# A change to a kernel

A Trainium2 kernel in raw Bass. Each change is traced through the code before it is run; then its result is given, and at the end why.

## The inputs

From the reference program:

~~~python
kernel_name = 'mk_adj_resnorm_d2_adj_r2_bc81e4'
_drawn_inputs = setup_inputs
def setup_inputs(seed: int=0):
    np.random.seed(seed)
    _w = jnp.asarray
    def _rec_inputs():
        import jax
        import jax.numpy as jnp
        _gk = jax.random.key(seed)
        x = -0.0005207 + 1.001 * jax.random.normal(jax.random.fold_in(_gk, 1), (8192, 128), jnp.float32)
        _a = jax.random.bernoulli(jax.random.fold_in(_gk, 2), 0.00195312, (8192, 8192))
        _a = jnp.logical_or(_a, jnp.swapaxes(_a, -1, -2))
        _a = jnp.logical_or(_a, jnp.eye(8192, dtype=bool))
        adj = _a.astype(jnp.int32)
        return (x, adj)
    x, adj = _rec_inputs()
    def _L0_gnn_setup():
        import jax, jax.numpy as jnp
        import numpy as np
        N = 4096
        D_IN = 128
        D_OUT = 128
        NEG_INF = -9000000000000000.0
        key = jax.random.key(seed)
        k1, k2, k3, k4 = jax.random.split(key, 4)
        node_features = jax.random.normal(k1, (N, D_IN), dtype=jnp.float32)
        adjacency_matrix = jax.random.randint(k2, (N, N), 0, 2, dtype=jnp.int32)
        W = jax.random.normal(k3, (D_OUT, D_IN), dtype=jnp.float32) / np.sqrt(D_IN)
        b_W = jnp.zeros((D_OUT,), dtype=jnp.float32)
        a_vec = jax.random.normal(k4, (2 * D_OUT,), dtype=jnp.float32) / np.sqrt(2 * D_OUT)
        b_a = jnp.zeros((1,), dtype=jnp.float32)
        return {'node_features': node_features, 'adjacency_matrix': adjacency_matrix, 'W': W, 'b_W': b_W, 'a_vec': a_vec, 'b_a': b_a}
    _L0_gnn_all = _L0_gnn_setup()
    _L0_gnn_in = {k: v for k, v in _L0_gnn_all.items() if k in ('W', 'b_W', 'a_vec', 'b_a')}
    del _L0_gnn_all
    def _L1_gnn_setup():
        import jax, jax.numpy as jnp
        import numpy as np
        N, IN_DIM, OUT_DIM = (4096, 128, 128)
        NEG_INF = -1000000000.0
        key = jax.random.key(seed)
        k1, k2, k3, k4 = jax.random.split(key, 4)
        X = jax.random.normal(k1, (N, IN_DIM), dtype=jnp.float32)
        A = jax.random.randint(k2, (N, N), 0, 2).astype(jnp.int32)
        W_fc = jax.random.normal(k3, (IN_DIM, OUT_DIM), dtype=jnp.float32) * (1.0 / np.sqrt(IN_DIM))
        b_fc = jnp.zeros((OUT_DIM,), dtype=jnp.float32)
        w_att = jax.random.normal(k4, (2 * OUT_DIM,), dtype=jnp.float32) * (1.0 / np.sqrt(2 * OUT_DIM))
        b_att = jnp.zeros((), dtype=jnp.float32)
        return {'X': X, 'A': A, 'W_fc': W_fc, 'b_fc': b_fc, 'w_att': w_att, 'b_att': b_att}
    _L1_gnn_all = _L1_gnn_setup()
    _L1_gnn_in = {k: v for k, v in _L1_gnn_all.items() if k in ('W_fc', 'b_fc', 'w_att', 'b_att')}
    del _L1_gnn_all
    return {'x': x, 'adj': adj, 'L0_gnn_W': _L0_gnn_in['W'], 'L0_gnn_b_W': _L0_gnn_in['b_W'], 'L0_gnn_a_vec': _L0_gnn_in['a_vec'], 'L0_gnn_b_a': _L0_gnn_in['b_a'], 'L1_gnn_W_fc': _L1_gnn_in['W_fc'], 'L1_gnn_b_fc': _L1_gnn_in['b_fc'], 'L1_gnn_w_att': _L1_gnn_in['w_att'], 'L1_gnn_b_att': _L1_gnn_in['b_att']}
def setup_inputs(seed=0):
    import zlib
    import numpy as np
    out = dict(_drawn_inputs(seed))
    spreads = {'L0_gnn_b_W': (0.0, 0.1), 'L1_gnn_b_fc': (0.0, 0.1)}
    factors = {}
    for name, (base, spread) in spreads.items():
        noise = np.random.default_rng([zlib.crc32(name.encode()), seed]).standard_normal(out[name].shape)
        drawn = base * np.exp(spread * noise) if base else spread * noise
        out[name] = jnp.asarray(drawn.astype(out[name].dtype))
    for name, factor in factors.items():
        out[name] = (out[name] * factor).astype(out[name].dtype)
    return out
~~~

## The kernel

This version passes the check below. Parts that the changes do not touch are left out, as marked.

~~~python
def build_two_layer_gat(nc, x, adj, w0, w0t, b0_col, b0, a12, ba, w1, b1, watt, packer, eye, out):
    import concourse.bass as bass
    from concourse import mybir
    from contextlib import ExitStack
    dt = mybir.dt
    F32, F16, F8 = dt.float32, dt.float16, dt.float8e4
    FLAG = dt.float8e3
    U8, U16, U32, I8, I32 = dt.uint8, dt.uint16, dt.uint32, dt.int8, dt.int32
    ALU, ACT, AX = mybir.AluOpType, mybir.ActivationFunctionType, mybir.AxisListType
    MAX = bass.bass_isa.ReduceOp.max
    ds = bass.ds
    P = 128
    N, D = x.shape
    TILES = N // P
    QUARTERS = 4
    CH = N // QUARTERS
    JQ = CH // P
    JH = TILES // 2
    QK = CH // (2 * P)
    WCOLS = CH // 2
    HALF = D + 1
    COLS = 2 * HALF
# ... lines 23 to 25 left out
    GJ = 8
    NG = TILES // GJ
    SLOPE = 0.2
    EPS = 1e-5
    LO = 2.0 ** 11
    TOP = 2.0 ** 25
    MASK = 0x4040
# ... lines 33 to 39 stand in the diff
    x_tiles = x.rearrange("(k p e) d -> e k p d", p=P, e=2)
    out_tiles = out.rearrange("(k p e) d -> e k p d", p=P, e=2)
    words_dram = nc.dram_tensor("words_dram", (TILES, P, WCOLS), U16, kind="Internal").ap()
    xh_dram = nc.dram_tensor("xh_dram", (TILES, P, 2 * D), F32, kind="Internal").ap()
    def row(dram, t):
        return dram[ds(t, 1)].rearrange("o p d -> p (o d)")
# ... lines 46 to 48 left out
    with ctx:
        def sb(name, shape, dtype):
            return ctx.enter_context(nc.sbuf_tensor(name, shape, dtype))
        def pb(name, shape, dtype):
            return ctx.enter_context(nc.psum_tensor(name, shape, dtype))
        def sem(name):
            return ctx.enter_context(nc.semaphore(name))
        s2_row = sb("s2_row", [P, N], F32)
        wts_pos = sb("wts_pos", [P, TILES, COLS], F16)
        wts_neg = sb("wts_neg", [P, TILES, COLS], F16)
        adj_in = sb("adj_in", [P, QUARTERS, CH], I32)
        h1_all = adj_in[:, :, :].rearrange("p q c -> p (q c)").bitcast(F32).rearrange("p (t d) -> p t d", d=D)
        present = sb("present", [P, QUARTERS, CH], U8)
        words_in = present[:, :, :].rearrange("p q c -> p (q c)").bitcast(U16).rearrange(
            "p (s w) -> p s w", w=WCOLS)
        edges = sb("edges", [P, QUARTERS, CH], U8)
        codes = sb("codes", [P, 2, CH], U8)
        words = sb("words", [P, 2, QK, P], U16)
# ... lines 67 to 73 left out
        XBUFS = 4
        acc = sb("acc", [P, 2, 2 * COLS], F32)
        early = NG // 2
        under_masks = masks[:, 1].rearrange("p a k i -> p (a k i)").bitcast(F32)
        slots_pos = [scratch[:, n % 2, :] for n in range(NG)]
        low_wts = wts_pos[:, :, :].rearrange("p t c -> p (t c)").bitcast(F32)
        slots_neg = [under_masks[:, n * GJ * D:(n + 1) * GJ * D] for n in range(early)] + [
# ... lines 81 to 88 stand in the diff
        num = scratch[:, 0, 6 * D:6 * D + HALF]
        guarded = sb("guarded", [P, HALF], F32)
        pre = scratch[:, 0, 4 * D:6 * D].rearrange("p (b d) -> p b d", b=2)
        w0_sb = sb("w0_sb", [P, D], F32)
        h_rhs = sb("h_rhs", [P, D + 2], F32)
        b0_row = sb("b0_row", [P, D], F32)
        w1_sb = sb("w1_sb", [P, D], F32)
        eye_sb = sb("eye_sb", [P, P], F32)
        rep = sb("rep", [P, P], F32)
        x1T_sb = rep
        ones = w0_sb
        b1_row = sb("b1_row", [P, D], F32)
        wdst_row = sb("wdst_row", [P, D], F32)
        mean_row = sb("mean_row", [P, HALF], F32)
        hsum = h_rhs[:, 0:D]
        a12_sb = sb("a12_sb", [P, 2], F32)
        b0_sb = sb("b0_sb", [P, 1], F32)
        dn = sb("dn", [P, 2, TILES, 2], F16)
        ba_sb = sb("ba_sb", [P, 1], F32)
        s12 = sb("s12", [P, TILES, 2], F32)
        s_dst = sb("s_dst", [P, TILES], F32)
# ... lines 110 to 113 left out
        alpha = sb("alpha", [P, TILES], F32)
        beta = sb("beta", [P, TILES], F32)
        v = sb("v", [P, 2, TILES], F32)
# ... lines 117 to 123 stand in the diff
        minus_half = sb("minus_half", [P, 1], F32)
        iszero = sb("iszero", [P, 1], F32)
        rden = sb("rden", [P, 2], F32)
# ... lines 127 to 129 left out
        rstd = sb("rstd", [P, 2], F32)
        psum = pb("psum", [P, 8, 512], F32)
# ... lines 132 to 137 stand in the diff
        const_in, eye_in, later_in = sem("const_in"), sem("eye_in"), sem("later_in")
        w0t_in, bias_in, dve_const, branch_half = sem("w0t_in"), sem("bias_in"), sem("dve_const"), sem("branch_half")
        x_in_landed = [sem(f"x_in_landed{k}") for k in range(XSLOTS)]
        small_done, h_rhs_ready = sem("small_done"), sem("h_rhs_ready")
        xT_done, xT_copied = sem("xT_done"), sem("xT_copied")
        h_done, h_added, h_out = sem("h_done"), sem("h_added"), sem("h_out")
        s2_done, s2_copied = sem("s2_done"), sem("s2_copied")
        setup = sem("setup")
        hmax_in, hmax_out = sem("hmax_in"), sem("hmax_out")
        hsum_done, h_summed = sem("hsum_done"), sem("h_summed")
        bias_ready, rows_in, rows_out, exp_out = sem("bias_ready"), sem("rows_in"), sem("rows_out"), sem("exp_out")
        scaled, s12_made = sem("scaled"), sem("s12_made")
# ... lines 150 to 152 left out
        den_step = sem("den_step")
        adj_landed = [sem(f"adj_landed{q}") for q in range(QUARTERS)]
        present_made, signs_made, branch_made = sem("present_made"), sem("signs_made"), sem("branch_made")
        edges_low, edges_high = sem("edges_low"), sem("edges_high")
        pairs_made, codes_made = sem("pairs_made"), sem("codes_made")
        words_turned = [sem("words_turned0"), sem("words_turned1")]
        words_stored = [sem("words_stored0"), sem("words_stored1")]
        shares_done = sem("shares_done")
        masks_made, acc_done, acc_copied = sem("masks_made"), sem("acc_done"), sem("acc_copied")
        x_res_landed = [sem("x_res_landed0"), sem("x_res_landed1")]
        fold, stats_made, veps_made, rstd_made = sem("fold"), sem("stats_made"), sem("veps_made"), sem("rstd_made")
        x1_made, x1T_done, x1T_copied, h1_done = sem("x1_made"), sem("x1T_done"), sem("x1T_copied"), sem("h1_done")
        h1_biased, h1_made, hsum_added = sem("h1_biased"), sem("h1_made"), sem("hsum_added")
# ... lines 166 to 173 stand in the diff
        fold1, stats1, veps1, rstd1, out_made = sem("fold1"), sem("stats1"), sem("veps1"), sem("rstd1"), sem("out_made")
        out_stored = [sem("out_stored0"), sem("out_stored1")]
        act_passed, dve_passed, pe_passed, sp_passed = sem("act_passed"), sem("dve_passed"), sem("pe_passed"), sem("sp_passed")
        block = ctx.enter_context(nc.Block())
        CONSTS = 3
        LATER = 3
        def product(engine, slot, vkind, g, src):
            return engine.tensor_tensor(
                slot.rearrange("p (j d) -> p j d", d=D), src[:, GJ * g:GJ * (g + 1), :],
                vK[:, vkind, GJ * g:GJ * (g + 1)].unsqueeze(2).to_broadcast([P, GJ, D]), ALU.mult)
        def denominator_columns(engine, wts, vkind, g):
            return engine.tensor_copy(wts[:, GJ * g:GJ * (g + 1), :].rearrange("p j (s c) -> p j s c", s=2)[:, :, :, D],
                                      dn[:, vkind, GJ * g:GJ * (g + 1), :])
        def high_half(wts, slot, g, scale):
            return nc.scalar.mul(wts[:, GJ * g:GJ * (g + 1), 0:D], slot.rearrange("p (j d) -> p j d", d=D), scale)
        def low_half(wts, vkind, slot, g):
            denominator_columns(nc.vector, wts, vkind, g)
# ... lines 191 to 203 stand in the diff
            return masks[:, 1 if isinstance(t, int) and t in (2, 3) else 0, b]
        @block.sync
        def _(sp):
            def load_x(c):
                if c >= XSLOTS:
                    sp.wait_ge(xT_done, c - XSLOTS + 1)
# ... lines 210 to 278 left out
            for t in range(1, 5):
                iteration(t)
            with sp.Fori(0, (TILES - 10) // 2) as u:
# ... lines 282 to 289 stand in the diff
                             xh_dram[GJ * g:GJ * (g + 1), :, D:2 * D].rearrange("t p d -> p t d")).then_inc(
                    h1_in[g], 16)
            def load_words(t, b, first=False):
                if not first:
                    sp.wait_ge(any_made, t - 1)
                sp.dma_start(words_in[:, b, :], row(words_dram, t)).then_inc(words_landed[b], 16)
            def load_x1(t, b, first=False):
                if first:
                    sp.wait_ge(fold, STEPS0 * (TILES - 1 + b))
                else:
                    sp.wait_ge(fold1, STEPS1 * (t - 1))
                sp.dma_start(x_res[:, b, :], xh_dram[ds(t, 1), :, 0:D].rearrange(
                    "o p d -> p (o d)")).then_inc(x1_landed[b], 16)
# ... lines 303 to 324 stand in the diff
                for b in range(2):
                    t = 2 * u + b + 2
                    load_words(t + 2, b)
                    load_x1(t, b)
                    store_out(b, u)
            for b in range(2):
                load_x1(TILES - 2 + b, b)
                store_out(b, JH - 2)
# ... lines 333 to 337 left out
        def _(act):
# ... lines 339 to 434 left out
            def iteration(n, u=0, last=False):
                copy_acc(n - 1, u)
                if n == 3:
                    copy_x1T(0)
                if n >= 4:
                    copy_x1T(n - 2, u)
                if not last:
                    make_present(0, n + 3, u)
                    if n == 3:
                        copy_x1T(1)
                    make_present(1, n + 3, u)
                    make_signs(2, n + 3, u)
                    make_present(2, n + 3, u)
                    make_signs(3, n + 3, u)
                    make_present(3, n + 3, u)
            for t in range(1, 5):
                iteration(t)
# ... lines 452 to 487 stand in the diff
            nc.vector.memset(minus_half[:, :], -0.5)
            nc.vector.memset(eps[:, :], EPS)
# ... lines 490 to 492 left out
            nc.vector.tensor_tensor(cst[:, 8:9], small_ps[:, 2:3], ba_sb[:, 0:1], ALU.add).then_inc(h_rhs_ready, 1)
# ... lines 494 to 560 left out
            def step(ins):
                steps[0] += 1
                ins.then_inc(setup, 1)
                dve.wait_ge(setup, steps[0])
# ... lines 565 to 578 left out
            def scales(layer_done):
                step(nc.vector.tensor_scalar(cst[:, 5:6], cst[:, 1:2], 1e-30, None, ALU.max))
                step(nc.vector.tensor_scalar(cst[:, 5:6].bitcast(I32), cst[:, 5:6].bitcast(I32), 0x7F800000,
                                             None, ALU.bitwise_and))
                step(nc.vector.reciprocal(cst[:, 6:7], cst[:, 5:6]))
                nc.vector.tensor_scalar(cst[:, 8:9], cst[:, 6:7], 1.0 / N, None, ALU.mult)
                step(nc.vector.tensor_scalar(cst[:, 7:8], cst[:, 6:7], TOP, None, ALU.mult))
            def scaled_v(kinds):
                if 1 in kinds:
                    nc.vector.tensor_scalar(vK[:, 1, :], v[:, 1, :], cst[:, 7:8], None, ALU.mult)
                else:
                    nc.vector.tensor_scalar(vK[:, 1, :], v[:, 0, :], cst[:, 7:8], 1.0 / LO, ALU.mult, ALU.mult)
                nc.vector.tensor_scalar(vK[:, 0, :], v[:, 0, :], cst[:, 7:8], None, ALU.mult).then_inc(scaled, 1)
            def scaled_denominators(kinds):
                for kind in kinds:
                    nc.vector.tensor_scalar(vD[:, kind, :], v[:, kind, :], TOP, None, ALU.mult).then_inc(den_step, 1)
                den_steps[0] += len(kinds)
                dve.wait_ge(den_step, den_steps[0])
            def denominators(kinds):
                for kind in kinds:
                    nc.vector.tensor_scalar(dn[:, kind, :, 0], vD[:, kind, :], 1.0 / LO, None, ALU.mult).then_inc(den_step, 1)
                dve.wait_ge(den_step, den_steps[0] + len(kinds))
                for kind in kinds:
                    nc.vector.scalar_tensor_tensor(dn[:, kind, :, 1], dn[:, kind, :, 0], -LO, vD[:, kind, :],
                                                   ALU.mult, ALU.add).then_inc(den_step, 1)
                den_steps[0] += 2 * len(kinds)
                dve.wait_ge(den_step, den_steps[0])
# ... lines 606 to 611 left out
            def unpack(src, dst, odd):
                for q in range(QUARTERS):
                    last = unpack_quarter(src, dst, odd, q)
                return last
            def make_masks(n, u=0):
                t, b = 2 * u + n, n % 2
                dve.wait_ge(words_turned[b], 16 * (u + n // 2 + 1))
                if n == 2:
                    for q in range(QUARTERS - 1, -1, -1):
                        dve.wait_ge(shares_done, 2 * (QUARTERS - q))
                        for kind in range(2):
                            last = unpack_quarter(words[:, b], masks[:, b, kind], 1 - kind, q)
                    last.then_inc(masks_made, 1)
                    return
                if n > 2:
                    dve.wait_ge(acc_done, t - 1)
                unpack(words[:, b], masks[:, b, 1], 0)
                unpack(words[:, b], masks[:, b, 0], 1).then_inc(masks_made, 1)
            den_steps = [0]
# ... lines 631 to 655 stand in the diff
                chained(nc.vector.bn_stats(bn[:, :], pre[:, b, :]))
                dve.sem_inc(dve_passed, 1)
                nc.vector.bn_aggr(mv[:, b, :], bn[:, :]).then_inc(stats, 1)
            def normalise(t, b, ready, made, stored, nth):
# ... lines 660 to 662 left out
                nc.vector.tensor_scalar(xh[:, b, 0:D], pre[:, b, :], mv[:, b, 0:1], rstd[:, b:b + 1],
                                        ALU.subtract, ALU.mult).then_inc(made, 1)
            def finish_h1(n, u=0):
                t, b = 2 * u + n, n % 2
                dve.wait_ge(h1_done, t + 1)
                if n:
# ... lines 669 to 678 stand in the diff
                    dve.wait_ge(lo_pos, n - 1)
                product(nc.vector, slots_pos[n], 0, g, h_all).then_inc(y_pos, 1)
                if n in neg_on_dve:
                    if n >= early + 2:
                        dve.wait_ge(lo_neg, n - 1)
                    product(nc.vector, slots_neg[n], 1, g, h_all).then_inc(y_neg_dve, 1)
# ... lines 685 to 690 left out
            for n in range(NG):
# ... lines 692 to 704 left out
                if n in (2, 4, 7):
                    make_edges_low((2, 4, 7).index(n) + 1)
                if n == 5:
                    dve.wait_ge(lo_neg, early)
                    make_masks(1)
                dve.wait_ge(hi_pos, n + 1)
# ... lines 711 to 736 stand in the diff
                iteration(t)
# ... lines 738 to 790 stand in the diff
            with dve.Fori(0, (TILES - 4) // 2) as u:
                for k in range(2):
                    iteration1(2 * u + k + 3, 1 - k, u + 2, 16 * u + 48)
            iteration1(TILES - 1, 1, JH, None, last=True)
            iteration1(TILES, 0, JH, None, last=True)
        @block.gpsimd
        def _(pool):
            pool.wait_ge(hmax_in, CHUNKS + 1)
            nc.gpsimd.partition_all_reduce(cst[:, 0:2], cst[:, 0:2], P, MAX).then_inc(hmax_out, 1)
            def inverse_std(t, b, made, veps_s, done):
                pool.wait_ge(made, t + 1)
                nc.gpsimd.tensor_tensor(veps[:, :], mv[:, b, 1:2], eps[:, :], ALU.add).then_inc(veps_s, 1)
                pool.wait_ge(veps_s, t + 1)
                nc.gpsimd.tensor_tensor(rstd[:, b:b + 1], veps[:, :], minus_half[:, :], ALU.pow).then_inc(done, 1)
            def add_h(t, b):
                pool.wait_ge(h1_made, t + 1)
                nc.gpsimd.tensor_tensor(hsum[:, :], hsum[:, :], xh[:, b, D:2 * D], ALU.add).then_inc(hsum_added, 1)
# ... lines 808 to 813 stand in the diff
                    inverse_std(t, 1 - k, stats_made, veps_made, rstd_made)
                    add_h(t - 1, k)
# ... lines 816 to 837 stand in the diff
        @block.tensor
        def _(pe):
# ... lines 840 to 883 left out
            def multiply(t, b, jobs=()):
# ... lines 885 to 887 left out
                for j in range(TILES):
                    n, j = j, TILES - 1 - j
                    for kind, wts in ((1, wts_neg), (0, wts_pos)):
                        last = nc.tensor.matmul(acc_ps[b][kind][:, 0:COLS], stationary(masks[:, b, kind], j),
# ... lines 892 to 895 left out
                last.then_inc(acc_done, 1)
            def transpose_x1(t, b):
                pe.wait_ge(x1_made, t + 1)
                nc.tensor.transpose(x1T_ps[:, 0:P], xh[:, b, 0:D], eye_sb[:, :]).then_inc(x1T_done, 1)
            def make_h1(t, older=True):
                pe.wait_ge(x1T_copied, t + 1)
# ... lines 902 to 907 stand in the diff
                if n == 3:
                    jobs += [(2, lambda: transpose_x1(0, 0)), (8, lambda: make_h1(0, older=False)),
# ... lines 910 to 917 stand in the diff
            pe.wait_ge(h_rhs_ready, 4)
            for j in range(TILES - 1, -1, -1):
                last = nc.tensor.matmul(mean_ps[:, 0:D], ones[:, :], h_all[:, j, :], start=(j == TILES - 1),
                                        stop=(j == 0))
                if j % GJ == 0:
# ... lines 923 to 931 left out
            beside = {5: (0, 1, 2), 6: (3, 4, 5), 7: (6, 7)}
            pe.wait_ge(masks_made, 1)
            for n in range(NG):
# ... lines 935 to 937 left out
                if n == NG - 1:
                    pe.wait_ge(shares_done, NG)
                    pe.sem_inc(acc_done, 1)
                for m in beside.get(n, ()):
                    if m == 0:
# ... lines 943 to 980 stand in the diff
                    multiply1(2 * u + b, b)
def kernel(x, adj, L0_gnn_W, L0_gnn_b_W, L0_gnn_a_vec, L0_gnn_b_a, L1_gnn_W_fc, L1_gnn_b_fc, L1_gnn_w_att,
# ... lines 983 to 1000 left out
    ins = [nc.dram_tensor(name, a.shape, mybir.dt.from_np(a.dtype), kind="ExternalInput").ap()
# ... lines 1002 to 1005 left out
~~~

## The check

Each version is built for the chip and then run in the instruction-level simulator with its race detector on. The run must end, and the outputs must be finite and agree with the reference within bounds. A version can fail by a data race, a semaphore race, a deadlock, NaN or inf, wrong values, a read of memory that it has not written, or a refusal by the build. The simulator fills memory that was never written with NaN and refuses most reads of bytes that still belong to an earlier tile.

## Change 1, to the kernel above

~~~diff
--- before.py
+++ after.py
@@ -33,7 +33,7 @@
     NEG_BYTE = 31
     POS_BITS = 0x20202020
     STEPS0 = 8
-    STEPS1 = 7
+    STEPS1 = 8
     adj_v = adj.rearrange("(k p e) (q c) -> e k p q c", p=P, e=2, q=QUARTERS)
     x_chunks = x.rearrange("(c k p e) d -> c p k (e d)", k=XT // 2, p=P, e=2)
     XSLOTS = 4
@@ -81,8 +81,14 @@
             (low_wts[:, 0:GJ * D], acc[:, :, :].rearrange("p b c -> p (b c)")[:, 0:GJ * D])[n % 2]
             for n in range(early, NG)]
         neg_on_dve = (0, 3, 6)
-        slots1 = [wts_neg[:, :, :].rearrange("p t c -> p (t c)").bitcast(F32)[:, g * GJ * D:(g + 1) * GJ * D]
-                  for g in range(NG)]
+        FIRST = NG - 1
+        TA = GJ * FIRST
+        wts_first = s2_row[:, :].bitcast(F16)[:, 0:TA * COLS].rearrange("p (t c) -> p t c", c=COLS)
+        flat_edges = edges[:, :, :].rearrange("p q c -> p (q c)").bitcast(F32)
+        flat_present = present[:, :, :].rearrange("p q c -> p (q c)").bitcast(F32)
+        slots1 = (flat_edges[:, 0:GJ * D], flat_edges[:, GJ * D:2 * GJ * D], flat_present[:, GJ * D:2 * GJ * D],
+                  codes[:, :, :].rearrange("p b c -> p (b c)").bitcast(F32))
+        y1_on_dve = (0, 1)
         x_res = sb("x_res", [P, 2, D], F32)
         xh = scratch[:, 0, 0:4 * D].rearrange("p (b d) -> p b d", b=2)
         total = scratch[:, 1, 0:COLS]
@@ -117,7 +123,9 @@
         vK = sb("vK", [P, 2, TILES], F32)
         vD = guarded[:, 0:2 * TILES].rearrange("p (k t) -> p k t", k=2)
         chunk_max = sb("chunk_max", [P, CHUNKS], F32)
-        hmax_t = sb("hmax_t", [P, TILES], F32)
+        top = sb("top", [P, 4], F32)
+        k1 = sb("k1", [P, 8], F32)
+        scale_first = sb("scale_first", [P, 1], F32)
         cst = sb("cst", [P, 10], F32)
         sig_bias = sb("sig_bias", [P, 1], F32)
         eps = sb("eps", [P, 1], F32)
@@ -132,6 +140,8 @@
         bank = [psum[:, i, :] for i in range(8)]
         acc_ps = [(bank[0], bank[1]), (bank[2], bank[3])]
         x1T_ps, h1_ps = bank[6], bank[7]
+        top_ps, square_ps = bank[6][:, 2 * P:3 * P], bank[4]
+        acc1_ps = [(bank[0], bank[1]), (bank[2], bank[3]), (bank[4], bank[5])]
         xT_ps, s2_ps, small_ps, mean_ps = bank[0:2], bank[6:8], bank[7], bank[5]
         def h_ps(b):
             return psum[:, 2 + 2 * b:4 + 2 * b, 0:2 * (D + 2)].rearrange("p n (k c) -> p n k c", c=D + 2)
@@ -166,8 +176,9 @@
         xh_stored = [sem("xh_stored0"), sem("xh_stored1")]
         h1_in = [sem(f"h1_in{g}") for g in range(NG)]
         max1_in, max1_out = sem("max1_in"), sem("max1_out")
-        y1, hi1, lo1 = sem("y1"), sem("hi1"), sem("lo1")
-        y1_pool, left1, lo1_pool = sem("y1_pool"), sem("left1"), sem("lo1_pool")
+        y1_dve, y1_act, hi1, lo1 = sem("y1_dve"), sem("y1_act"), sem("hi1"), sem("lo1")
+        shifted, scale_made = sem("shifted"), sem("scale_made")
+        squared, squares_summed, k1_in, k1_out = sem("squared"), sem("squares_summed"), sem("k1_in"), sem("k1_out")
         words_landed = [sem("words_landed0"), sem("words_landed1")]
         any_made, masks1_made, acc1_done, acc1_copied = sem("any_made"), sem("masks1_made"), sem("acc1_done"), sem("acc1_copied")
         x1_landed = [sem("x1_landed0"), sem("x1_landed1")]
@@ -191,13 +202,6 @@
             return nc.vector.scalar_tensor_tensor(
                 wts[:, GJ * g:GJ * (g + 1), HALF:HALF + D], wts[:, GJ * g:GJ * (g + 1), 0:D], -LO,
                 slot.rearrange("p (j d) -> p j d", d=D), ALU.mult, ALU.add)
-        def left_over(wts, slot, g):
-            blocks = slot.rearrange("p (j d) -> p j d", d=D)
-            return nc.gpsimd.tensor_tensor(blocks, blocks, wts[:, GJ * g:GJ * (g + 1), 0:D], ALU.subtract)
-        def low_from_left_over(wts, slot, g):
-            return nc.scalar.mul(wts[:, GJ * g:GJ * (g + 1), HALF:HALF + D], slot.rearrange("p (j d) -> p j d", d=D), LO)
-        pool_groups = [g for g in range(NG) if g % 3 == 2 or g == NG - 1]
-        dve_groups = [g for g in range(NG) if g not in pool_groups]
         def stationary(mask, j):
             return mask[:, j // 2, :].rearrange("p (i e) -> p i e", e=2)[:, :, j % 2].bitcast(F8)
         def mask1(t, b):
@@ -282,8 +286,8 @@
                 for k in range(2):
                     iteration(k + 5, u)
             iteration(TILES - 5)
-            for t in range(TILES - 4, TILES):
-                iteration(t, fed=False, turned=t + 2 < TILES, stored=t + 1 < TILES)
+            for t in range(TILES - 4, TILES - 2):
+                iteration(t, fed=False)
             sp.wait_ge(present_made, 4 * TILES)
             def load_h1(g):
                 sp.dma_start(h1_all[:, GJ * g:GJ * (g + 1), :],
@@ -303,22 +307,24 @@
             def store_out(b, u):
                 sp.wait_ge(out_made, 2 * u + b + 1)
                 sp.dma_start(node_rows(out_tiles, b, u), xh[:, b, 0:D]).then_inc(out_stored[b], 16)
-            for b in range(2):
-                sp.wait_ge(words_stored[b], 16 * JH)
+            for g in range(FIRST):
+                load_h1(g)
+            iteration(TILES - 2, fed=False, turned=False)
             sp.wait_ge(edges_high, TILES)
             for t in range(2):
+                sp.wait_ge(words_stored[t], 16 * JH)
                 load_words(t, t, first=True)
-            sp.wait_ge(xh_stored[0], 16 * (JH - 1))
-            sp.wait_ge(xh_stored[1], 16 * (JH - 1))
-            for g in range(NG - 1):
-                load_h1(g)
+            iteration(TILES - 1, fed=False, turned=False, stored=False)
+            for b in range(2):
+                sp.wait_ge(xh_stored[b], 16 * (JH - 1))
+            sp.dma_start(h1_all[:, TA:TILES - 2, :],
+                         xh_dram[TA:TILES - 2, :, D:2 * D].rearrange("t p d -> p t d")).then_inc(h1_in[FIRST], 16)
+            load_x1(0, 0, first=True)
             for t in range(TILES - 2, TILES):
                 store_xh(t)
             for b in range(2):
                 sp.wait_ge(xh_stored[b], 16 * JH)
-            load_h1(NG - 1)
-            for t in range(2):
-                load_x1(t, t, first=True)
+            load_x1(1, 1, first=True)
             for t in (0, 1):
                 load_words(t + 2, t)
             with sp.Fori(0, (TILES - 4) // 2) as u:
@@ -452,36 +458,59 @@
             with act.Fori(0, (TILES - 8) // 2) as u:
                 for k in range(2):
                     iteration(k + 5, u)
-            for t in range(TILES - 3, TILES):
-                iteration(t, last=True)
+            def high_first(g):
+                if g == 0:
+                    act.wait_ge(branch_made, TILES)
+                if g in y1_on_dve:
+                    act.wait_ge(y1_dve, g + 1)
+                else:
+                    act.wait_ge(h1_in[g], 16)
+                    if g >= len(slots1):
+                        act.wait_ge(lo1, g - len(slots1) + 1)
+                    slot = slots1[g % len(slots1)].rearrange("p (j d) -> p j d", d=D)
+                    for j in range(GJ):
+                        last = nc.scalar.mul(slot[:, j, :], h1_all[:, GJ * g + j, :],
+                                             vK[:, 0, GJ * g + j:GJ * g + j + 1])
+                    last.then_inc(y1_act, 1)
+                    act.wait_ge(y1_act, g - len(y1_on_dve) + 1)
+                high_half(wts_first, slots1[g % len(slots1)], g, 1.0 / LO).then_inc(hi1, 1)
+            iteration(TILES - 3, last=True)
+            act.wait_ge(shifted, 1)
+            nc.scalar.activation(v[:, 0, 0:TA], s_dst[:, 0:TA], ACT.Exp, bias=top[:, 1:2]).then_inc(exp_out, 1)
+            for g in y1_on_dve:
+                high_first(g)
+            act.wait_ge(scaled, 2)
+            act.wait_ge(words_turned[1], 16 * JH)
+            high_first(2)
+            iteration(TILES - 2, last=True)
+            high_first(3)
+            high_first(4)
+            iteration(TILES - 1, last=True)
+            high_first(5)
             copy_x1T(TILES - 2)
+            high_first(6)
             copy_acc(TILES - 1)
             copy_x1T(TILES - 1)
-            act.wait_ge(max1_out, 3)
-            nc.scalar.activation(v[:, 0, :], s_dst[:, :], ACT.Exp, bias=cst[:, 3:4]).then_inc(exp_out, 1)
-            def lo_half1(g):
-                act.wait_ge(left1, pool_groups.index(g) + 1)
-                low_from_left_over(wts_pos, slots1[g], g).then_inc(lo1_pool, 1)
-            for g in range(NG):
-                if g in pool_groups:
-                    act.wait_ge(y1_pool, pool_groups.index(g) + 1)
-                    high_half(wts_pos, slots1[g], g, 1.0).then_inc(hi1, 1)
-                else:
-                    act.wait_ge(y1, dve_groups.index(g) + 1)
-                    high_half(wts_pos, slots1[g], g, 1.0 / LO).then_inc(hi1, 1)
-                if g - 1 in pool_groups:
-                    lo_half1(g - 1)
-            lo_half1(NG - 1)
-            def copy_acc1(t, b, older=True):
+            act.wait_ge(shifted, 2)
+            nc.scalar.activation(v[:, 0, TA:TILES], s_dst[:, TA:TILES], ACT.Exp, bias=top[:, 3:4]).then_inc(exp_out, 1)
+            nc.scalar.activation(scale_first[:, :], top[:, 0:1], ACT.Exp, bias=top[:, 3:4]).then_inc(scale_made, 1)
+            act.wait_ge(y1_dve, len(y1_on_dve) + 1)
+            high_half(wts_neg, slots1[0], FIRST, 1.0 / LO).then_inc(hi1, 1)
+            def copy_acc1(n, u=0):
+                t, b = 2 * u + n, n % 2
                 act.wait_ge(acc1_done, t + 1)
-                if older:
+                if n == 0:
+                    act.wait_ge(scale_made, 1)
+                if n >= 2:
                     act.wait_ge(fold1, STEPS1 * (t - 2) + 1)
-                nc.scalar.copy(acc[:, b, 0:COLS], acc_ps[b][0][:, 0:COLS]).then_inc(acc1_copied, 1)
-            copy_acc1(0, 0, older=False)
-            copy_acc1(1, 1, older=False)
-            with act.Fori(1, JH) as u:
-                for b in range(2):
-                    copy_acc1(2 * u + b, b)
+                first, rest = acc1_ps[2 if n == 2 else b]
+                nc.scalar.mul(acc[:, b, 0:COLS], first[:, 0:COLS], scale_first[:, 0:1])
+                nc.scalar.copy(acc[:, b, COLS:2 * COLS], rest[:, 0:COLS]).then_inc(acc1_copied, 1)
+            for t in range(4):
+                copy_acc1(t)
+            with act.Fori(0, (TILES - 4) // 2) as u:
+                for k in range(2):
+                    copy_acc1(k + 4, u)
         @block.vector
         def _(dve):
             nc.vector.memset(sig_bias[:, :], -32.0).then_inc(dve_const, 1)
@@ -631,25 +660,23 @@
             scales(0)
             dve.wait_ge(exp_out, 1)
             scaled_v((0, 1))
-            def fold_tile(done, t, b, two_branches, copied, landed, nth, stats):
+            def fold_tile(done, t, b, descale, copied, landed, nth, stats):
                 n = [0]
-                count = STEPS0 if two_branches else STEPS1
+                count = STEPS0
                 def chained(ins):
                     n[0] += 1
                     ins.then_inc(done, 1)
                     dve.wait_ge(done, count * t + n[0])
                 dve.wait_ge(copied, t + 1)
-                src = acc[:, b, 0:COLS]
-                if two_branches:
-                    chained(nc.vector.tensor_tensor(total[:, :], acc[:, b, 0:COLS], acc[:, b, COLS:2 * COLS], ALU.add))
-                    src = total[:, :]
+                chained(nc.vector.tensor_tensor(total[:, :], acc[:, b, 0:COLS], acc[:, b, COLS:2 * COLS], ALU.add))
+                src = total[:, :]
                 chained(nc.vector.scalar_tensor_tensor(num[:, :], src[:, HALF:COLS], 1.0 / LO, src[:, 0:HALF],
                                                        ALU.mult, ALU.add))
                 chained(nc.vector.tensor_scalar(iszero[:, :], num[:, D:HALF], 0.0, None, ALU.is_equal))
                 chained(nc.vector.scalar_tensor_tensor(guarded[:, :], mean_row[:, :], iszero[:, 0:1], num[:, :],
                                                        ALU.mult, ALU.add))
                 chained(nc.vector.reciprocal(rden[:, 0:1], guarded[:, D:HALF]))
-                chained(nc.vector.tensor_scalar(rden[:, 1:2], rden[:, 0:1], cst[:, 5:6], None, ALU.mult))
+                chained(nc.vector.tensor_scalar(rden[:, 1:2], rden[:, 0:1], descale, None, ALU.mult))
                 dve.wait_ge(landed, nth)
                 chained(nc.vector.scalar_tensor_tensor(pre[:, b, :], guarded[:, 0:D], rden[:, 1:2], x_res[:, b, :],
                                                        ALU.mult, ALU.add))
@@ -669,10 +696,10 @@
                     dve.wait_ge(hsum_added, t)
                 nc.vector.tensor_tensor(xh[:, b, D:2 * D], h1_ps[:, 0:D], b1_row[:, :], ALU.add).then_inc(h1_biased, 1)
                 dve.wait_ge(h1_biased, t + 1)
+                if n >= TILES - 2:
+                    nc.vector.tensor_tensor(h1_all[:, n, :], h1_ps[:, 0:D], b1_row[:, :], ALU.add)
                 nc.vector.scalar_tensor_tensor(num[:, 0:D], xh[:, b, D:2 * D], 1.0, wdst_row[:, :], ALU.mult,
-                                               ALU.mult, accum_out=s_dst[:, ds(t, 1)])
-                nc.vector.tensor_reduce(hmax_t[:, ds(t, 1)], xh[:, b, D:2 * D], AX.X, ALU.max,
-                                        apply_absolute_value=True).then_inc(h1_made, 1)
+                                               ALU.mult, accum_out=s_dst[:, ds(t, 1)]).then_inc(h1_made, 1)
             def products(n):
                 g = NG - 1 - n
                 if n >= 2:
@@ -711,26 +738,83 @@
                 low_half(wts_pos, 0, slots_pos[n], g).then_inc(lo_pos, 1)
                 dve.wait_ge(hi_neg, n + 1)
                 low_half(wts_neg, 1, slots_neg[n], g).then_inc(lo_neg, 1)
+            dve.wait_ge(later_in, 16 * LATER)
+            nc.vector.tensor_tensor(b0_row[:, :], w1_sb[:, :], w1_sb[:, :], ALU.mult).then_inc(squared, 1)
             dve.wait_ge(hsum_done, 1)
             nc.vector.memset(mean_row[:, D:HALF], 1.0)
             step(nc.vector.tensor_scalar(mean_row[:, 0:D], mean_ps[:, 0:D], cst[:, 8:9], None, ALU.mult))
-            def iteration(n, u=0, masked=True, coded=True, branched=True):
+            def bound_features():
+                dve.wait_ge(squares_summed, 1)
+                step(nc.vector.tensor_reduce(k1[:, 4:5], square_ps[:, 0:D], AX.X, ALU.max))
+                nc.vector.tensor_scalar(k1[:, 4:5], k1[:, 4:5], float(D), 1e-30, ALU.mult, ALU.max).then_inc(k1_in, 1)
+                nc.vector.tensor_reduce(k1[:, 6:7], b1_row[:, :], AX.X, ALU.max, apply_absolute_value=True)
+            def scale_features():
+                dve.wait_ge(k1_out, 1)
+                step(nc.vector.scalar_tensor_tensor(k1[:, 7:8], k1[:, 5:6], k1[:, 4:5], k1[:, 6:7], ALU.mult, ALU.add))
+                step(nc.vector.tensor_scalar(k1[:, 0:1].bitcast(I32), k1[:, 7:8].bitcast(I32), 0x7F800000,
+                                             None, ALU.bitwise_and))
+                step(nc.vector.reciprocal(k1[:, 1:2], k1[:, 0:1]))
+                nc.vector.tensor_scalar(k1[:, 3:4], k1[:, 1:2], 1.0 / N, None, ALU.mult)
+                step(nc.vector.tensor_scalar(k1[:, 2:3], k1[:, 1:2], TOP, None, ALU.mult))
+            def largest(nth, last):
+                dve.wait_ge(h1_made, last)
+                nc.vector.tensor_reduce(top[:, 2:3], s_dst[:, 0:last], AX.X, ALU.max).then_inc(max1_in, 1)
+            def shift(nth):
+                dve.wait_ge(max1_out, nth)
+                at = 2 * nth - 2
+                step(nc.vector.tensor_reduce(top[:, at:at + 1], top_ps, AX.X, ALU.max))
+                nc.vector.tensor_scalar(top[:, at + 1:at + 2], top[:, at:at + 1], -1.0, None, ALU.mult).then_inc(
+                    shifted, 1)
+            def scaled_v1(first, last):
+                nc.vector.tensor_scalar(vK[:, 0, first:last], v[:, 0, first:last], k1[:, 2:3], None, ALU.mult).then_inc(
+                    scaled, 1)
+            def denominators1(first, last):
+                step(nc.vector.tensor_scalar(vD[:, 0, first:last], v[:, 0, first:last], TOP, None, ALU.mult))
+                step(nc.vector.tensor_scalar(dn[:, 0, first:last, 0], vD[:, 0, first:last], 1.0 / LO, None, ALU.mult))
+                step(nc.vector.scalar_tensor_tensor(dn[:, 0, first:last, 1], dn[:, 0, first:last, 0], -LO,
+                                                    vD[:, 0, first:last], ALU.mult, ALU.add))
+            def product1(g):
+                dve.wait_ge(h1_in[g], 16)
+                product(nc.vector, slots1[0 if g == FIRST else g], 0, g, h1_all).then_inc(y1_dve, 1)
+            def low1(g):
+                dve.wait_ge(hi1, g + 1)
+                low_half(wts_neg if g == FIRST else wts_first, 0, slots1[0 if g == FIRST else g % len(slots1)],
+                         g).then_inc(lo1, 1)
+            def join_words1(t, b, nth):
+                dve.wait_ge(words_landed[b], nth)
+                flat = words[:, b].rearrange("p k i -> p (k i)")
+                nc.vector.scalar_tensor_tensor(flat, words_in[:, b, :], 1, words_in[:, b, :],
+                                               ALU.logical_shift_right, ALU.bitwise_or).then_inc(any_made, 1)
+            def unpack1(t, b, older=False):
+                dve.wait_ge(any_made, t + 1)
+                if older:
+                    dve.wait_ge(acc1_done, t - 1)
+                unpack(words[:, b], mask1(t, b), 0).then_inc(masks1_made, 1)
+            def iteration(n, u=0, masked=True, coded=True, branched=True, beside=(), after=()):
                 t = 2 * u + n
                 if masked:
                     make_masks(n + 1, u)
+                if n == 2:
+                    bound_features()
                 if n == 3:
                     finish_h1(0)
                 if coded:
                     make_edges_high(n + 2, u)
                     make_codes(n + 2, u)
-                fold_tile(fold, t - 1, 1 - n % 2, True, acc_copied, x_res_landed[(n - 1) % 2],
+                fold_tile(fold, t - 1, 1 - n % 2, cst[:, 5:6], acc_copied, x_res_landed[(n - 1) % 2],
                           16 * (u + (n - 1) // 2 + 1), stats_made)
+                for job in after:
+                    job()
                 if branched:
                     make_branch(n + 3, u)
                 if n >= 3:
                     finish_h1(n - 2, u)
+                for job in beside:
+                    job()
                 normalise(t - 1, 1 - n % 2, rstd_made, x1_made, xh_stored[(n - 1) % 2],
                           16 * (u + (n - 1) // 2) if n >= 3 else None)
+                if n == 2:
+                    scale_features()
                 if branched:
                     make_edges_low(n + 3, u)
             for t in range(1, 5):
@@ -738,53 +822,48 @@
             with dve.Fori(0, (TILES - 8) // 2) as u:
                 for k in range(2):
                     iteration(k + 5, u)
-            iteration(TILES - 3, branched=False)
-            iteration(TILES - 2, coded=False, branched=False)
-            iteration(TILES - 1, masked=False, coded=False, branched=False)
+            iteration(TILES - 3, branched=False, after=(lambda: largest(1, TA),))
+            shift(1)
+            dve.wait_ge(signs_made, 2 * TILES)
+            dve.wait_ge(exp_out, 2)
+            scaled_v1(0, TA)
+            dve.wait_ge(scaled, 2)
+            product1(0)
+            product1(1)
+            denominators1(0, TA)
+            low1(0)
+            iteration(TILES - 2, coded=False, branched=False, after=(lambda: low1(1), lambda: low1(2)))
+            dve.wait_ge(acc_done, TILES - 1)
+            def masks1_first(t):
+                join_words1(t, t, 16)
+                unpack1(t, t)
+            iteration(TILES - 1, masked=False, coded=False, branched=False,
+                      after=(lambda: masks1_first(0),), beside=(lambda: low1(3),))
+            masks1_first(1)
+            low1(4)
             finish_h1(TILES - 2)
-            def make_masks1(t, b, older=True, nth=None):
-                dve.wait_ge(words_landed[b], nth)
-                flat = words[:, b].rearrange("p k i -> p (k i)")
-                nc.vector.scalar_tensor_tensor(flat, words_in[:, b, :], 1, words_in[:, b, :],
-                                               ALU.logical_shift_right, ALU.bitwise_or).then_inc(any_made, 1)
-                dve.wait_ge(any_made, t + 1)
-                if older:
-                    dve.wait_ge(acc1_done, t - 1)
-                elif t < 2:
-                    dve.wait_ge(acc_done, TILES - 1)
-                unpack(words[:, b], mask1(t, b), 0).then_inc(masks1_made, 1)
-            make_masks1(0, 0, older=False, nth=16)
-            make_masks1(1, 1, older=False, nth=16)
-            fold_tile(fold, TILES - 1, 1, True, acc_copied, x_res_landed[1], 16 * JH, stats_made)
+            low1(5)
+            low1(6)
+            fold_tile(fold, TILES - 1, 1, cst[:, 5:6], acc_copied, x_res_landed[1], 16 * JH, stats_made)
+            join_words1(2, 0, 32)
             normalise(TILES - 1, 1, rstd_made, x1_made, xh_stored[1], 16 * (JH - 1))
+            unpack1(2, 0)
             finish_h1(TILES - 1)
-            dve.wait_ge(h1_made, TILES)
-            nc.vector.tensor_reduce(cst[:, 0:1], s_dst[:, :], AX.X, ALU.max)
-            nc.vector.tensor_reduce(cst[:, 1:2], hmax_t[:, :], AX.X, ALU.max).then_inc(max1_in, 1)
-            dve.wait_ge(max1_out, 1)
-            nc.vector.tensor_scalar(cst[:, 3:4], cst[:, 0:1], -1.0, None, ALU.mult).then_inc(max1_out, 2)
-            scales(1)
-            dve.wait_ge(exp_out, 2)
-            scaled_v((0,))
-            scaled_denominators((0,))
-            dve.wait_ge(scaled, 2)
-            def low1(g):
-                dve.wait_ge(hi1, g + 1)
-                low_half(wts_pos, 0, slots1[g], g).then_inc(lo1, 1)
-            for n, g in enumerate(dve_groups):
-                dve.wait_ge(h1_in[g], 16)
-                product(nc.vector, slots1[g], 0, g, h1_all).then_inc(y1, 1)
-                if n == 0:
-                    denominators((0,))
-                if n:
-                    low1(dve_groups[n - 1])
-            low1(dve_groups[-1])
+            largest(2, TILES)
+            shift(2)
+            dve.wait_ge(exp_out, 3)
+            scaled_v1(TA, TILES)
+            dve.wait_ge(scaled, 3)
+            product1(FIRST)
+            denominators1(TA, TILES)
+            low1(FIRST)
             dve.wait_ge(hsum_done, 2)
-            nc.vector.tensor_scalar(mean_row[:, 0:D], h1_ps[:, 0:D], cst[:, 8:9], None, ALU.mult)
+            nc.vector.tensor_scalar(mean_row[:, 0:D], h1_ps[:, 0:D], k1[:, 3:4], None, ALU.mult)
             def iteration1(t, b, nth, nth_w, last=False, older=True):
-                if not last:
-                    make_masks1(t + 1, 1 - b, older=not isinstance(t, int) or t > 2, nth=nth_w)
-                fold_tile(fold1, t - 1, 1 - b, False, acc1_copied, x1_landed[1 - b], 16 * nth, stats1)
+                if not last and (not isinstance(t, int) or t > 1):
+                    join_words1(t + 1, 1 - b, nth_w)
+                    unpack1(t + 1, 1 - b, older=not isinstance(t, int) or t > 2)
+                fold_tile(fold1, t - 1, 1 - b, k1[:, 0:1], acc1_copied, x1_landed[1 - b], 16 * nth, stats1)
                 normalise(t - 1, 1 - b, rstd1, out_made, out_stored[1 - b], 16 * (nth - 1) if older else None)
             iteration1(1, 1, 1, 32, older=False)
             iteration1(2, 0, 1, 32, older=False)
@@ -808,6 +887,8 @@
             pool.wait_ge(hsum_done, 1)
             nc.gpsimd.memset(hsum[:, :], 0.0)
             inverse_std(0, 0, stats_made, veps_made, rstd_made)
+            pool.wait_ge(k1_in, 1)
+            nc.gpsimd.tensor_tensor(k1[:, 5:6], k1[:, 4:5], minus_half[:, :], ALU.pow).then_inc(k1_out, 1)
             with pool.Fori(0, (TILES - 2) // 2) as u:
                 for k in range(2):
                     t = 2 * u + k + 1
@@ -816,22 +897,6 @@
             inverse_std(TILES - 1, 1, stats_made, veps_made, rstd_made)
             add_h(TILES - 2, 0)
             add_h(TILES - 1, 1)
-            pool.wait_ge(max1_in, 1)
-            nc.gpsimd.partition_all_reduce(cst[:, 0:2], cst[:, 0:2], P, MAX).then_inc(max1_out, 1)
-            pool.wait_ge(den_step, 7)
-            def subtract1(n):
-                g = pool_groups[n]
-                pool.wait_ge(hi1, g + 1)
-                denominator_columns(nc.gpsimd, wts_pos, 0, g)
-                left_over(wts_pos, slots1[g], g).then_inc(left1, 1)
-            for n, g in enumerate(pool_groups):
-                pool.wait_ge(h1_in[g], 16)
-                product(nc.gpsimd, slots1[g], 1, g, h1_all).then_inc(y1_pool, 1)
-                if n == 1:
-                    pool.wait_ge(den_step, 9)
-                if n:
-                    subtract1(n - 1)
-            subtract1(len(pool_groups) - 1)
             with pool.Fori(0, JH) as u:
                 for b in range(2):
                     inverse_std(2 * u + b, b, stats1, veps1, rstd1)
@@ -902,6 +967,9 @@
                 if older:
                     pe.wait_ge(h1_made, t)
                 nc.tensor.matmul(h1_ps[:, 0:D], x1T_sb[:, :], w1_sb[:, :], start=True, stop=True).then_inc(h1_done, 1)
+            def turn_top(nth):
+                pe.wait_ge(max1_in, nth)
+                nc.tensor.transpose(top_ps, top[:, 2:3].to_broadcast([P, P]), eye_sb[:, :]).then_inc(max1_out, 1)
             def iteration(n, u=0):
                 t, b = 2 * u + n, n % 2
                 jobs = []
@@ -910,8 +978,10 @@
                              (16, lambda: transpose_x1(1, 1)), (30, lambda: make_h1(1))]
                 if n >= 4:
                     jobs += [(6, lambda: transpose_x1(t - 2, b)), (24, lambda: make_h1(t - 2))]
+                if n == TILES - 3:
+                    jobs.append((46, lambda: turn_top(1)))
                 if n == TILES - 1:
-                    jobs += [(48, lambda: transpose_x1(t - 1, 1 - b)), (60, lambda: make_h1(t - 1))]
+                    jobs += [(46, lambda: transpose_x1(t - 1, 1 - b)), (56, lambda: make_h1(t - 1))]
                 multiply(t, b, jobs)
             pe.wait_ge(later_in, 16 * LATER)
             pe.wait_ge(h_out, CHUNKS)
@@ -943,38 +1013,48 @@
                         pe.wait_ge(masks_made, 2)
                     done = share(1, m)
             done.then_inc(acc_done, 1)
+            pe.wait_ge(squared, 1)
+            nc.tensor.matmul(square_ps[:, 0:D], ones[:, :], b0_row[:, :], start=True, stop=True).then_inc(squares_summed, 1)
             for t in range(2, 5):
                 iteration(t)
-            with pe.Fori(0, (TILES - 6) // 2) as u:
+            with pe.Fori(0, (TILES - 8) // 2) as u:
                 for k in range(2):
                     iteration(k + 5, u)
+            iteration(TILES - 3)
+            iteration(TILES - 2)
             iteration(TILES - 1)
-            transpose_x1(TILES - 1, 1)
-            make_h1(TILES - 1)
-            pe.wait_ge(hsum_added, TILES)
-            pe.wait_ge(h1_made, TILES)
-            nc.tensor.matmul(h1_ps[:, 0:D], ones[:, :], hsum[:, :], start=True, stop=True).then_inc(hsum_done, 1)
-            pe.wait_ge(masks1_made, 2)
-            for g in range(NG):
-                if g in pool_groups:
-                    pe.wait_ge(lo1_pool, pool_groups.index(g) + 1)
-                else:
-                    pe.wait_ge(lo1, dve_groups.index(g) + 1)
-                for b in range(2):
-                    for j in range(GJ * g, GJ * (g + 1)):
-                        done = nc.tensor.matmul(acc_ps[b][0][:, 0:COLS], stationary(mask1(b, b), j),
-                                                wts_pos[:, j, :], start=(j == 0), stop=(j == TILES - 1))
-                    if g == NG - 1:
-                        done.then_inc(acc1_done, 1)
+            def add_mean():
+                pe.wait_ge(hsum_added, TILES)
+                pe.wait_ge(h1_made, TILES)
+                nc.tensor.matmul(h1_ps[:, 0:D], ones[:, :], hsum[:, :], start=True, stop=True).then_inc(hsum_done, 1)
+            def group1(to, mask, wts, g, first, last):
+                for j in range(GJ * g, GJ * (g + 1)):
+                    done = nc.tensor.matmul(to[:, 0:COLS], stationary(mask, j), wts[:, j, :],
+                                            start=(j == GJ * first), stop=(j == GJ * last + GJ - 1))
+                return done
+            between = {(0, 6): lambda: transpose_x1(TILES - 1, 1), (1, 1): lambda: make_h1(TILES - 1),
+                       (1, 3): lambda: turn_top(2), (2, 3): add_mean}
+            for t in range(3):
+                pe.wait_ge(masks1_made, t + 1)
+                if t < 2:
+                    pe.wait_ge(acc_copied, TILES - 1 + t)
+                for g in range(FIRST):
+                    if (t, g) in between:
+                        between[t, g]()
+                    if t == 0:
+                        pe.wait_ge(lo1, g + 1)
+                    group1(acc1_ps[t][0], mask1(t, t % 2), wts_first, g, 0, FIRST - 1)
+            pe.wait_ge(lo1, NG)
+            for t in range(3):
+                group1(acc1_ps[t][1], mask1(t, t % 2), wts_neg, FIRST, FIRST, FIRST).then_inc(acc1_done, 1)
             def multiply1(t, b):
                 pe.wait_ge(masks1_made, t + 1)
                 pe.wait_ge(acc1_copied, t - 1)
                 pe.sem_inc(pe_passed, 1)
-                for j in range(TILES):
-                    last = nc.tensor.matmul(acc_ps[b][0][:, 0:COLS], stationary(mask1(t, b), j),
-                                            wts_pos[:, j, :], start=(j == 0), stop=(j == TILES - 1))
-                last.then_inc(acc1_done, 1)
-            multiply1(2, 0)
+                for g in range(NG):
+                    done = group1(acc1_ps[b][g // FIRST], mask1(t, b), wts_neg if g == FIRST else wts_first, g,
+                                  FIRST if g == FIRST else 0, FIRST if g == FIRST else FIRST - 1)
+                done.then_inc(acc1_done, 1)
             multiply1(3, 1)
             with pe.Fori(2, JH) as u:
                 for b in range(2):
~~~

### Trace

1. Hunks in order.
 - STEPS1 goes 7 to 8.
 - slots1 moves to `edges`, half of `present`, and `codes`. wts_first aliases s2_row, with FIRST = 7 and TA = 56.
 - hmax_t goes; top, k1 and scale_first are new.
 - New PSUM views: top_ps (bank 6, columns 256:384), square_ps (bank 4), acc1_ps (banks 0 to 5).
 - Semaphores y1_dve, y1_act, shifted, scale_made, squared, squares_summed, k1_in and k1_out are new. The GpSimd helpers go.
 - SP tail: h1 loads, word loads and x1 loads are reordered.
 - ScalarE tail: high_first interleaved with the last iterations; copy_acc1 scales and copies.
 - VectorE: a fold of eight steps, h1_all written for tiles 62 and 63, new helpers, a new tail.
 - GpSimd: one pow added, group work removed. TensorE: square matmul, turn_top, group1, `between`.

2. Sizes. TILES = 64, CH = 2048, COLS = 258, JH = 32. wts_first needs 56*258 = 14448 F16 elements; s2_row holds 16384. `edges` is 8192 bytes, two slots of 4096. `present` gives bytes 4096 to 8191, while words_in[:, 0:2] takes bytes 0 to 4095. `codes` is 4096 bytes, one slot. The views fit without overlap.

3. STEPS1: does the chain agree? fold_tile chains total, num, iszero, guarded, rden, the descale, pre and bn_stats: eight. The count `STEPS0` is also 8, so it agrees.

4. Feature bound. `squared` follows the wait on later_in; TensorE then sums over ones into bank 4, and VectorE reads after squares_summed. GpSimd raises k1[:, 4:5] to minus_half after k1_in, all in SBUF. k1[:, 5:6]*k1[:, 4:5] is the square root, plus the largest bias. GpSimd reaches the pow after inverse_std(0), which needs only VectorE iteration 1. No cycle lies here.

5. Softmax in two parts. Group 7 uses exp(s - m2), the others exp(s - m1). scale_first is Exp(top[:, 0:1] + top[:, 3:4]) = exp(m1 - m2), applied to `first` in copy_acc1. `shifted` 2 orders the read. The arithmetic holds.

6. Bank 6. shift(1) reads top_ps after VectorE's iteration(61), whose normalise has already raised x1_made to 61. TensorE's transpose_x1(60), job 6 of iteration 62, waits for just that value and writes bank 6. Does another line hold it until shift(1) has read? The printed lines show none; the head of multiply is left out. The Trainium skill's PSUM page counts a TensorE write beside a VectorE read of one bank and quadrant as a collision even at other columns. This stays a possible fault, dependent on timing.

7. Early h1 loads. load_h1(0..6) follows SP iterations 60 and 61 and present_made 256. Are rows 0 to 55 stored? Iteration 63 is the last before the explicit store_xh(62), and the next wait asks 31 stores of each parity, so iteration t appears to store tile t - 2, though its lines are left out. Storing tile 59 would need h1_made 60, which follows normalise(59) and normalise(58). Those waited for 29 stores of each parity, tiles 0 to 57. Rows 56 to 61 have the explicit `16 * (JH - 1)` wait.

8. Does VectorE's product1(0) before iteration(62) block SP? It waits h1_in[0], issued after SP iteration 61. That iteration would need h1 of tile 59, made in VectorE iteration 61. ScalarE reaches the Exp after `shifted` 1, then high_first(0), (1), (2) before copy_acc(61). These need y1_dve 2, scaled 2 and words_turned[1] = 512, all raised earlier. low1(1) and low1(2) in VectorE iteration 62 wait hi1 of 2 and 3, which follow. This stretch advances.

9. masks1_first. join_words1(0, 0, 16) waits words_landed[0] of 16. SP issues that load after iteration 62 and words_stored[0] = 512, so `words_landed[0]` holds 16. The second join takes 16 on words_landed[1]. Masks of tiles 0 and 1 go to masks[:, 0], freed by `dve.wait_ge(acc_done, TILES - 1)`.

10. The next join is `join_words1(2, 0, 32)`, between fold_tile(63) and normalise(63). It waits words_landed[0] of 32. Who raises it from 16 to 32? The only incrementer is load_words, and the second load on b = 0 is `load_words(t + 2, t)` with t = 0.

11. What stands in front of that load on SP's stream? In the new order: iteration(63), the xh_stored waits of 16*31, the load of h1_all[:, 56:62], load_x1(0), `for t in range(TILES - 2, TILES): store_xh(t)`, then `sp.wait_ge(xh_stored[b], 16 * JH)` for both b, then load_x1(1), and only then load_words(2, 0).

12. Can xh_stored[1] reach 512 before the join? That takes the store of tile 63. The body of store_xh is left out, but the row holds x1 and h1 of tile 63. normalise(63) writes xh[:, 1, 0:D]; finish_h1(63) writes xh[:, 1, D:2*D]. Both follow the join on VectorE. A store that obeys its data must wait for x1_made 64 or h1_made 64, and neither can rise while VectorE stands at the join.

13. The ring with values: VectorE holds at words_landed[0] >= 32 (value 16); SP holds in store_xh(63) or at xh_stored[1] >= 512 (value 496); tile 63's row needs VectorE's next instructions. In the removed code both early joins asked only for 16, and the join asking 32 came in iteration1(1), after finish_h1(63). Could a store without a wait let SP through? It would send x1 of tile 63 before it was made, and load_x1(63) takes it back as the residual; a passing base cannot have that store.

14. Other engines. ScalarE's copy_x1T(63) waits for TensorE's transpose, which waits for x1_made 64 at `between` (0, 6); TensorE stalls there too. Nothing outside the ring raises words_landed.

15. Weighing: the ring of steps 10 to 13 is met on every schedule, near the end of layer 0. The bank 6 overlap comes a little earlier but depends on timing. The forecast is that the run stops with VectorE, SP, TensorE and ScalarE waiting on each other: a deadlock.

Verdict before the run: it deadlocks (chance of passing: 4 in 100).

### Result

The version failed with a data race.

~~~text
PsumBankConflict: PSUM bank conflict (core 0): PE WRITE(psum) and the earlier DVE READ(psum) both use PSUM bank 6, partitions 0-31, and nothing orders them: the earlier instruction is DVE instruction #1692 and engine PE is only synchronized with DVE instructions through #1691.
Prior Instruction I-1909 : DVE TensorReduce wait:S[max1_out]>=1 out=[dt.float32@top_set:[[4, 128], [1, 1]]] in=[dt.float32@psum_set+3328:[[4096, 128], [1, 128]]] op=AluOpType.max axis=AxisListType.X  update:S[setup]++1
Current Instruction I-3879 :  PE Matmult wait:S[x1_made]>=61 out=[dt.float32@psum_set+3072:[[4096, 128], [1, 128]]] in=[dt.float32@eye_sb_set:[[128, 128], [1, 128]], dt.float32@scratch_set:[[2048, 128], [1, 128]]] start_tensor_calc=True stop_tensor_calc=True is_transpose=True tile_size=(128, 128) tile_position=(0, 0)  update:S[x1T_done]++1
~~~

## Trying a fix

Step 6 found this fault: DVE #1692 is the reduce of shift(1) over top_ps, and `x1_made` >= 61 lets PE write bank 6 before it has read. PE must wait for `shifted` 1. Steps 10 to 13 hold too: words of tile 2 must load before `store_xh(63)`, so that is mended as well.

~~~diff
--- before.py
+++ after.py
@@ -321,4 +321,6 @@
                          xh_dram[TA:TILES - 2, :, D:2 * D].rearrange("t p d -> p t d")).then_inc(h1_in[FIRST], 16)
             load_x1(0, 0, first=True)
+            for t in (0, 1):
+                load_words(t + 2, t)
             for t in range(TILES - 2, TILES):
                 store_xh(t)
@@ -326,6 +328,4 @@
                 sp.wait_ge(xh_stored[b], 16 * JH)
             load_x1(1, 1, first=True)
-            for t in (0, 1):
-                load_words(t + 2, t)
             with sp.Fori(0, (TILES - 4) // 2) as u:
                 for b in range(2):
@@ -1022,4 +1022,5 @@
                     iteration(k + 5, u)
             iteration(TILES - 3)
+            pe.wait_ge(shifted, 1)
             iteration(TILES - 2)
             iteration(TILES - 1)
~~~

`shifted` rises after the reduce of top_ps has completed, and shift(1) needs only turn_top(1) from TensorE, so the new wait closes the conflict without a cycle. The moved loads wait for any_made 1 and 2, which both joins raise before tile 63's row is needed; words_landed counts stay 16 and 32. The left-out waits and the many new tail overlaps, never yet reached by the run, are the remaining risk. Chance of passing: 72 in 100.

The patched version failed with a data race.

~~~text
RaceCondition: Single-core race (core 0)
WRITE(scratch) without proper synchronization with prior op READ(scratch) that updates xh_stored0 to 512, but this WRITE only waited on xh_stored0 >= 496. The prior op is SDMA packets on HWDGE queue of SP (qSPDynamicHW) engines 0,1,2,3,4,5,6,7,8,9,10,11,12,13,14,15 (#542 on engine 0).
Prior Instruction I-439 :  SP DMACopy wait:S[h1_made]>=63 out=[dt.float32@xh_dram_set+2031616:[[256, 128], [1, 256]]] in=[dt.float32@scratch_set:[[2048, 128], [1, 256]]] queue=qSPDynamicHW mode=Copy oob_is_err=True cce_op=AluOpType.bypass single_packet=False ant_dge_precooked=True  update:S[xh_stored0]+=16
[cut]
~~~

### A second try, on top of the first

The bank 6 conflict is gone and a race it hid now shows. The SP DMACopy that waits `h1_made` >= 63 and writes xh_dram at 2031616, row 62, is `store_xh(62)`; it reads xh[:, 0, :] in scratch and takes xh_stored0 to 512. The text is cut before the writing instruction. It is most likely normalise(0) from `iteration1(1, 1, 1, 32, older=False)`, whose count is None: VectorE last waited 16 * 31 = 496, in normalise(62). The removed code issued `load_x1(0, 0, first=True)` after both 512 waits, so x1_landed[0] covered the store. The change issues it before the stores, so it covers nothing. VectorE needs its own wait for 16 * JH before that call; moving the load back would undo the early load. Tile 1 is covered, since `load_x1(1, 1, first=True)` still follows both waits.

~~~diff
--- before.py
+++ after.py
@@ -866,4 +866,5 @@
                 fold_tile(fold1, t - 1, 1 - b, k1[:, 0:1], acc1_copied, x1_landed[1 - b], 16 * nth, stats1)
                 normalise(t - 1, 1 - b, rstd1, out_made, out_stored[1 - b], 16 * (nth - 1) if older else None)
+            dve.wait_ge(xh_stored[0], 16 * JH)
             iteration1(1, 1, 1, 32, older=False)
             iteration1(2, 0, 1, 32, older=False)
~~~

xh_stored[0] ends at 512, 32 stores of 16, and the last of them needs only h1_made 63 and SP reaching it, both before VectorE's new wait. So the wait can neither hang nor be overtaken by a further increment, and normalise(0) then follows the read. What remains is the first stretch of layer 1: the copies scaled by scale_first, the three accumulators and the values, which the run may not yet have confirmed. Chance of passing: 82 in 100.

The patched version passed the check.

The pass confirms the three edits together and, by timing nothing, no gain; the patched version was not run on a chip. It cures the faults. `pe.wait_ge(shifted, 1)` holds all of iteration 62, though only job 6 needs it; the job could hold it. "a race it hid" is false: the change's `load_words(2, 0)` followed both 512 waits; the first try moved it. The ring rested on the left-out body of `store_xh`.

## Why change 1 failed

The rule, from the message and the Trainium skill's PSUM page alike, is that two engines on one bank and quadrant need an order, whatever the columns. Before the change nothing of the maximum lay in PSUM: GpSimd reduced it across partitions in SBUF, so bank 6 held no `top_ps` to protect.

By the PSUM page a chip would be harmed if the accesses overlapped: wrong data and error 1004 (not run).

The second race has its own rule: a write must be ordered after the last DMA that reads its bytes, and a landed load proves what its issuer had waited for, but nothing of a DMA issued after it. The change left that proof to `load_words(2, 0)`, issued behind the waits on `xh_stored` and waited for in `join_words1(2, 0, 32)`; the words of tile 3 are first waited for after `normalise(0)`. The first try broke the ring by moving that load earlier, and with the move the proof went, so `normalise(0)` got a wait of its own.

The trace in hindsight. Step 6 found the exact pair, then closed with "This stays a possible fault, dependent on timing". That assumed the detector needs a real overlap. It reports accesses that "nothing orders", so the missing semaphore sufficed.

Step 15 itself put this overlap earlier than the ring, yet ranked the ring first. The ring lies at `join_words1(2, 0, 32)`, near tile 63, two tiles later.

The ring of steps 10 to 13 follows from the printed order, save for the body of `store_xh`, but the run stopped before it, and no run had the change's load order without the bank conflict. The patched version does not have it: `load_words(2, 0)` and `load_words(3, 1)` stand before `store_xh` of tiles 62 and 63. That move needed a check of what the old place of the loads had ordered.

To carry over. When a change parks a small result in a PSUM bank that another engine still writes, find the semaphore that orders the next write after the read; different columns do not help, and a race detector needs no overlap in time to report it. When a load moves ahead of a wait, look for later writes that relied on it to carry that wait.
